# A change to a kernel

A Trainium2 kernel in raw Bass. Each change is traced through the code before it is run; then its result is given, and at the end why.

## The inputs

From the reference program:

~~~python
kernel_name = 'mk_xattn_seq_d1_seqx_r4_582dd6'
~~~

The reference program's inputs, by name, type and shape:

~~~text
x: float32 [8, 256, 1024]
ctx_4096: float32 [8, 256, 1024]
L0_xattn_Wq: float32 [1024, 1024]
L0_xattn_Aq: float32 [1024, 16]
L0_xattn_Bq: float32 [16, 1024]
L0_xattn_Wk: float32 [1024, 256]
L0_xattn_Ak: float32 [1024, 16]
L0_xattn_Bk: float32 [16, 256]
L0_xattn_Wv: float32 [1024, 256]
L0_xattn_Av: float32 [1024, 16]
L0_xattn_Bv: float32 [16, 256]
L0_xattn_Wo: float32 [1024, 1024]
L0_xattn_Ao: float32 [1024, 16]
L0_xattn_Bo: float32 [16, 1024]
~~~

## The kernel

This version passes the check below. Parts that the changes do not touch are left out, as marked.

~~~python
from contextlib import ExitStack
import concourse.bass as bass
from concourse import mybir
P = 128
NB = 8
S = 256
D = 1024
KT = D // P
HD = 32
NG = 8
GH = 4
KV = NG * HD
R = 4
LORA_SCALE = 2.0
SCORE_SCALE = float(HD) ** -0.5
SLOTS = 4 * NG
AHEAD = 2
NORM_AHEAD = 1
FIRST = 3
GROUP_MM = 3 * KT
FILL = 9
DMA = 16
F32 = mybir.dt.float32
F32R = mybir.dt.float32r
ALU = mybir.AluOpType
ACT = mybir.ActivationFunctionType
AXIS = mybir.AxisListType.X
PROLOGUE = [("k", 0, 0), ("k", 1, 0), ("v", 0, 0), ("v", 1, 0), ("q", 0, 0), ("q", 1, 0),
            ("q", 2, 0), ("q", 3, 0)]
PRO_Q = 4
BODY = [("q", 4, 0), ("q", 5, 0), ("k", 0, 1), ("q", 6, 0), ("q", 7, 0), ("k", 1, 1),
        ("q", 0, 1), ("q", 1, 1), ("v", 0, 1), ("v", 1, 1), ("q", 2, 1), ("q", 3, 1)]
LAST = [g for g in BODY if g[2] == 0]
PRO = len(PROLOGUE)
PER = len(BODY)
SPLITS_PER = sum(g[0] != "v" for g in BODY)
SPLITS_PRO = sum(g[0] != "v" for g in PROLOGUE)
assert PER * GROUP_MM == SLOTS * FILL
FOLD_KV, FOLD_Q, FOLD_O = 0, KT, 3 * KT
FOLDS = 5 * KT
WARM_UP = 48
OUT_SLOT = SLOTS - 4
Q3_EARLY, Q3_SLOT = 16, 4
W_RING = 6
KB = S // 32
def xattn(nc, xt, ct, xn, wq, wkv, wo, a4, b4kv, b4q, b4o, out):
    with ExitStack() as ctx:
        def sb(name, shape, dt):
            return ctx.enter_context(nc.sbuf_tensor(name, shape, dt))
        def sem(name):
            return ctx.enter_context(nc.semaphore(name))
        w_hl = [sb("w_hi", [P, KT, D], F32R), sb("w_lo", [P, KT, D], F32R)]
        wkv_hl = [sb("wkv_hi", [P, KT, 2 * KV], F32R), sb("wkv_lo", [P, KT, 2 * KV], F32R)]
        x_hl = [sb("x_hi", [P, KT, S], F32R), sb("x_lo", [P, KT, S], F32R)]
        c_hl = [sb("c_hi", [P, KT, S], F32R), sb("c_lo", [P, KT, S], F32R)]
        raw = sb("raw", [P, 4, 2 * S], F32)
        q_stage = sb("q_stage", [P, 2, 2, S], F32R)
        k_stage = sb("k_stage", [P, 2, 2, S], F32R)
        q_stack = sb("q_stack", [P, 2, GH, S], F32R)
        k_stack = sb("k_stack", [P, NG, S], F32R)
        v_stage = sb("v_stage", [P, 2, KV], F32)
        v_rep = sb("v_rep", [P, KB, KV], F32)
        probs = sb("probs", [P, 4, 2, S], F32)
        turned_p = sb("turned_p", [P, 2, 4, 2, KB, 32], F32)
        neg_max = sb("neg_max", [P, 4, 2], F32)
        sums = sb("sums", [P, 4, 2], F32)
        rsums = sb("rsums", [P, 4, 2], F32)
        ctx_stage = sb("ctx_stage", [P, 2, S], F32)
        ident = sb("ident", [P, P], F32)
        half_ident = sb("half_ident", [P, P], F32)
        lora = sb("lora", [P, 2, D], F32R)
        w_sum = sb("w_sum", [P, 2, 512], F32)
        probs_flat = probs[:].rearrange("p a b c -> p (a b c)")
        pt_flat = turned_p[:].rearrange("p a c h k q -> p (a c h k q)")
        lora_kv_a = q_stack[:].rearrange("p a b c -> p (a b c)")
        lora_kv_b = k_stack[:].rearrange("p a b -> p (a b)")
        w_raw = [pt_flat[:, 512 * i:512 * (i + 1)] for i in range(W_RING)]
        w_raw_o = [raw[:, i, :] for i in range(4)]
        b_kv_raw = pt_flat[:, 3072:3584]
        lora_stack = [(probs_flat[:, 0:2 * D], b_kv_raw, lora_kv_a[:, 0:2 * D],
                       lora_kv_b[:, 0:2 * KV], 3)] + [
            (probs_flat[:, 0:D], probs_flat[:, D:2 * D], lora[:, 0, :], lora[:, 1, :], 2)] * 2
        ctx_raw = [pt_flat[:, 2048 * i:2048 * (i + 1)].rearrange("p (g n) -> p g n", g=NG)
                   for i in (1, 0)]
        o_parts = (c_hl, x_hl)
        x_rows = [probs_flat[:, D * i:D * (i + 1)] for i in range(2)]
        out_rows = [raw[:, 2 * i:2 * i + 2, :].rearrange("p a b -> p (a b)") for i in range(2)]
        banks = ctx.enter_context(nc.psum_tensor("banks", [P, 8, 512], F32))
        score_bank = [banks[:, i, :] for i in range(2)]
        ctx_bank = [banks[:, 2 + i, :] for i in range(4)]
        out_bank = [banks[:, i, :] for i in (0, 6, 1, 7, 2, 3, 4, 5)]
        proj_bank = [banks[:, 6 + i, :] for i in range(2)]
        q_dram = nc.dram_tensor("q_parts", [4, 2, P, S], F32, kind="Internal").ap()
        k_dram = nc.dram_tensor("k_parts", [2, 2, P, S], F32, kind="Internal").ap()
        v_dram = nc.dram_tensor("v_rows", [S, KV], F32, kind="Internal").ap()
        ctx_dram = nc.dram_tensor("context", [NB, NG, P, S], F32, kind="Internal").ap()
        raw_in = [sem(f"raw_in{i}") for i in range(4)]
        w_in = [sem(f"w_in{i}") for i in range(W_RING)]
        wo_in = [sem(f"wo_in{i}") for i in range(4)]
# ... lines 100 to 104 left out
        v_stored = sem("v_stored")
        v_in = [sem(f"v_in{i}") for i in range(2)]
        ctx_stored = [sem(f"ctx_stored{i}") for i in range(2)]
        ctx_in = [sem(f"ctx_in{i}") for i in range(2)]
        rows_in = [sem(f"rows_in{i}") for i in range(2)]
        out_stored = [sem(f"out_stored{i}") for i in range(2)]
        sp_waits = sem("sp_waits")
        ident_zero = sem("ident_zero")
        ident_ready = sem("ident_ready")
        lora_hi = sem("lora_hi")
        lora_hi_a = sem("lora_hi_a")
        lora_hi_act = sem("lora_hi_act")
        lora_ready = sem("lora_ready")
        lora_b_ready = sem("lora_b_ready")
        fold_mm = sem("fold_mm")
        w_summed = sem("w_summed")
        w_hi_done = sem("w_hi_done")
        w_lo_dve = sem("w_lo_dve")
        w_lo_pool = sem("w_lo_pool")
# ... lines 124 to 128 left out
        proj_hi = sem("proj_hi")
        proj_out = sem("proj_out")
        scores_mm = sem("scores_mm")
        max_done = sem("max_done")
        exp_done = sem("exp_done")
        turned = sem("turned")
        pe_waits = sem("pe_waits")
        rsum_done = sem("rsum_done")
        norm_done = sem("norm_done")
        ctx_mm = sem("ctx_mm")
        ctx_done = sem("ctx_done")
        o_hi_done = sem("o_hi_done")
        o_ready = sem("o_ready")
        o_mm = sem("o_mm")
        o_out = sem("o_out")
        block = ctx.enter_context(nc.Block())
        def split_number(i, n):
            return n * SPLITS_PER + (SPLITS_PRO + sum(g[0] != "v" for g in BODY[:i]))
        def end_slot(i):
            return FIRST + (GROUP_MM * (i + 1) - 1) // FILL
        def fold_tile(f):
            return divmod(f - FOLD_Q, 2) if f < FOLD_O else ((f - FOLD_O) % KT, (f - FOLD_O) // KT)
        def w_raw_of(f):
            return w_raw[f % W_RING] if f < FOLD_O else w_raw_o[f % 4]
        def stack_ready(engine, n):
            engine.wait_ge(lora_ready, n + 1)
            engine.wait_ge(lora_b_ready, 2 * n + 2)
        def w_landed(f):
            if f < FOLD_O:
                return w_in[f % W_RING], DMA * (f // W_RING + 1)
            return wo_in[f % 4], DMA * ((f - FOLD_O) // 4 + 1)
        def pe_adds(f):
            return f % 2 == 0 if f < FOLD_O else f < FOLD_O + KT
        def sums_to(f):
            return sum(not pe_adds(i) for i in range(f + 1))
        def adds_to(f):
            return sum(pe_adds(i) for i in range(f + 1))
        def sum_of(f):
            return w_sum[:, (sums_to(f) - 1) % 2, :]
        def lows_done(engine, f):
            engine.wait_ge(w_lo_dve, adds_to(f))
            if sums_to(f):
                engine.wait_ge(w_lo_pool, sums_to(f))
        def fold_bank(f):
            return banks[:, f % 4, :] if f < FOLD_O else proj_bank[f % 2]
        def w_piece(f, part):
            if f < FOLD_Q:
                return wkv_hl[part][:, f, :]
            kt, half = fold_tile(f)
            return w_hl[part][:, kt, 512 * half:512 * (half + 1)]
        def fold_chunks(s):
            early = (16, 17, 19, 20, 21, 23, 24, 25)
            if s in early:
                return [FOLD_O + early.index(s)]
            return [FOLD_O + KT + 2 * (s - OUT_SLOT) + i for i in range(2)] if OUT_SLOT <= s < SLOTS else []
        def ctx_count(contexts):
            return contexts + 2
        def evicted(contexts):
            return contexts + 1
        @block.sync
        def _(sp):
            def wait(semaphore, value):
                sp.wait_ge(semaphore, value)
                if not isinstance(value, int):
                    sp.sem_inc(sp_waits, 1)
            def load_inputs(src, b, j):
                sp.dma_start(raw[:, j, :], src[b, :, 2 * S * j:2 * S * (j + 1)]).then_inc(raw_in[j], DMA)
            def load_w(f):
# ... lines 197 to 202 left out
                if before >= (0 if f < FOLD_O else FOLD_O):
                    if pe_adds(before):
                        wait(fold_mm, before + 1)
                    else:
                        wait(w_summed, sums_to(before))
                sp.dma_start(w_raw_of(f), src).then_inc(w_landed(f)[0], DMA)
            def stack_q(g, fills_of_stage, scores_before):
                wait(q_stored[g % 2], fills_of_stage * DMA)
                if scores_before is not None:
                    wait(scores_mm, scores_before)
                for r, part in enumerate((0, 1, 0)):
                    sp.dma_start(q_stack[HD * r:HD * (r + 1), g % 2].bitcast(F32),
                                 q_dram[g % 4, part].rearrange("(c p) n -> p c n", c=GH)).then_inc(q_stacked[g % 2], DMA)
            def load_ctx(v, i):
                sp.dma_start(ctx_raw[i], ctx_dram[v].rearrange("g p n -> p g n")).then_inc(ctx_in[i], DMA)
            def send_q(g, count):
                wait(proj_out, count)
                sp.dma_start(q_dram[g % 4].rearrange("h p n -> p h n"),
                             q_stage[:, g % 2].bitcast(F32)).then_inc(q_stored[g % 2], DMA)
            def send_v(count):
                wait(proj_out, count)
                sp.dma_start(v_dram.rearrange("(i p) n -> p i n", i=2), v_stage[:]).then_inc(v_stored, DMA)
            def load_v(m, fills, contexts):
                cols = slice(P * m, P * (m + 1))
                wait(v_stored, fills * DMA)
                if contexts is not None:
                    wait(ctx_mm, ctx_count(contexts))
                for r in range(4):
                    sp.dma_start(v_rep[32 * r:32 * (r + 1), :, cols],
                                 v_dram[:, cols].rearrange("(k p) n -> p k n", p=32)).then_inc(v_in[m], DMA)
            def send_k(m, count):
                wait(proj_out, count)
                sp.dma_start(k_dram[m].rearrange("h p n -> p h n"),
                             k_stage[:, m].bitcast(F32)).then_inc(k_stored[m], DMA)
            def stack_k(m, fills, scores_before):
                wait(k_stored[m], fills * DMA)
                if scores_before is not None:
                    wait(scores_mm, scores_before)
                for r, part in enumerate((0, 0, 1)):
                    sp.dma_start(k_stack[HD * r:HD * (r + 1), 4 * m:4 * m + 4].bitcast(F32),
                                 k_dram[m, part].rearrange("(c p) n -> p c n", c=4)).then_inc(k_stacked[m], DMA)
            for i in range(2):
# ... lines 245 to 257 left out
            for j in range(4):
                wait(c_ready, j + 1)
                load_inputs(xt, 0, j)
            for f in range(FOLD_Q + 4, FOLD_Q + W_RING):
# ... lines 262 to 281 left out
            def body(b, last):
# ... lines 283 to 287 left out
                def store_ctx(g):
                    wait(ctx_done, unit0 + evicted(g + 1))
                    sp.dma_start(ctx_dram[b, g], ctx_stage[:, g % 2]).then_inc(ctx_stored[g % 2], DMA)
                def send(i):
                    kind, g, _ = BODY[i] if not last else LAST[i]
                    if kind == "q":
                        send_q(g, group0 + (i + 1))
                    else:
                        send_k(g, group0 + (i + 1))
                pos = {g: i for i, g in enumerate(LAST if last else BODY)}
                for j in range(4):
                    wait(x_ready, b * 4 + (j + 1))
                    if not last:
                        load_inputs(ct, b + 1, j)
# ... lines 302 to 312 left out
                for j in range(4):
                    wait(c_ready, b * 4 + (j + 5))
                    if not last:
                        load_inputs(xt, b + 1, j)
# ... lines 317 to 324 left out
                if last:
                    send(pos["q", 7, 0])
                    stack_q(6, fills + 4, score0 + 20)
                    for g, loads in ((3, 2), (None, 2), (4, 1), (5, 3), (6, 2), (7, 2)):
                        for _ in range(loads):
                            load_w(next(late_w))
                        if g is None:
                            stack_q(7, fills + 4, score0 + 24)
                        else:
                            store_ctx(g)
                        if g == 6:
                            wait(ctx_mm, ctx_count(NB * NG - 1))
                            for i in range(2):
                                wait(ctx_stored[i], DMA * (1 + 2 * NG // 2))
                            load_ctx(1, 1)
                    return
                stack_k(0, b + 2, score0 + 16)
                send(pos["q", 6, 0])
                store_ctx(3)
                stack_q(6, fills + 4, score0 + 20)
                send(pos["q", 7, 0])
# ... lines 346 to 360 left out
                stack_q(2, fills + 6, score0 + 36)
            with sp.Fori(0, NB - 1) as b:
                body(b, False)
            body(NB - 1, True)
            def load_rows(v, h):
                sp.dma_start(x_rows[h], xn[v, P * h:P * (h + 1), :]).then_inc(rows_in[h], DMA)
            wait(turned, NB * SLOTS)
            for h in range(2):
                load_rows(0, h)
            wait(ctx_mm, ctx_count(NB * NG))
            load_ctx(2, 0)
            for i in range(2):
                wait(ctx_stored[i], DMA * (1 + NB * NG // 2))
            def out_batch(v, i, more_ctx, more_rows):
                if more_ctx:
                    wait(o_ready, v + 1)
                    load_ctx(v + 3, 1 - i)
                for h in range(2):
                    if not more_rows and h == 1:
                        for half in range(2):
                            cols = slice(512 * half, 512 * (half + 1))
                            wait(o_out, v * 4 + (3 + half))
                            sp.dma_start(out[v, P:2 * P, cols], out_rows[h][:, cols]).then_inc(out_stored[h], DMA)
                        continue
                    wait(o_out, v * 4 + (2 * h + 2))
                    sp.dma_start(out[v, P * h:P * (h + 1), :], out_rows[h]).then_inc(out_stored[h], DMA)
                    if more_rows:
# ... lines 388 to 393 left out
            for h in range(2):
                wait(out_stored[h], DMA * (NB + 1 + h))
        @block.gpsimd
        def _(pool):
            for i, (tile, value) in enumerate(((ident, 1.0), (half_ident, 0.5))):
                nc.gpsimd.memset(tile[:], 0.0).then_inc(ident_zero, 1)
                pool.wait_ge(ident_zero, i + 1)
                nc.gpsimd.affine_select(out=tile[:], in_=tile[:], compare_op=ALU.not_equal, fill=value,
                                        base=0, pattern=[[-1, P]],
                                        channel_multiplier=1).then_inc(ident_ready, 1)
            def c_low(j, count):
                cols = [t[:, 2 * j:2 * j + 2, :].rearrange("p a b -> p (a b)") for t in c_hl]
                pool.wait_ge(c_hi_done, count)
                nc.gpsimd.tensor_tensor(cols[1], raw[:, j, :], cols[0], ALU.subtract).then_inc(c_ready, 1)
            def w_low(f):
                pool.wait_ge(w_hi_done, f + 1)
                nc.gpsimd.tensor_tensor(w_piece(f, 1), sum_of(f), w_piece(f, 0),
                                        ALU.subtract).then_inc(w_lo_pool, 1)
            def stack_b_lows(n, before, count):
                pool.wait_ge(lora_hi, n + 1)
                pool.wait_ge(before, count)
                _, b_raw, _, b_dst, _ = lora_stack[n]
                for i, rows in enumerate((slice(32, 64), slice(96, 128))):
                    nc.gpsimd.tensor_tensor(b_dst[rows], b_raw[rows], b_dst[rows],
                                            ALU.subtract).then_inc(lora_b_ready, 1)
                    pool.wait_ge(lora_b_ready, 2 * n + i + 1)
            stack_b_lows(0, ident_ready, 2)
            for f in range(1, FOLD_Q, 2):
                w_low(f)
            stack_b_lows(1, w_lo_pool, sums_to(FOLD_Q - 1))
            for f in range(FOLD_Q + 1, FOLD_O, 2):
                w_low(f)
            stack_b_lows(2, w_lo_pool, sums_to(FOLD_O - 1))
            def normalize(m, c):
                pool.wait_ge(rsum_done, m + 1)
                nc.gpsimd.tensor_tensor(probs[:, c], probs[:, c],
                                        rsums[:, c, :].unsqueeze(2).broadcast_to([P, 2, S]),
                                        ALU.mult).then_inc(norm_done, 1)
            def slot(b, s, last):
                if 5 <= s < 9:
                    j = s - 5
                    c_low(j, b * 4 + (j + 5))
                if not (last and s + NORM_AHEAD >= SLOTS):
                    normalize(b * SLOTS + (s + NORM_AHEAD), (s + NORM_AHEAD) % 4)
                if last:
                    for f in fold_chunks(s):
                        if not pe_adds(f):
                            w_low(f)
# ... lines 442 to 449 left out
        def _(act):
            def high(parts, j, done, fills):
                act.wait_ge(raw_in[j], fills * DMA)
                nc.scalar.activation(parts[0][:, 2 * j:2 * j + 2, :].rearrange("p a b -> p (a b)"),
                                     raw[:, j, :], ACT.Copy).then_inc(done, 1)
            def w_high(f):
                if pe_adds(f):
                    act.wait_ge(fold_mm, f + 1)
                    nc.scalar.activation(w_piece(f, 0), fold_bank(f), ACT.Copy,
                                         scale=LORA_SCALE).then_inc(w_hi_done, 1)
                else:
                    act.wait_ge(w_summed, sums_to(f))
                    nc.scalar.activation(w_piece(f, 0), sum_of(f), ACT.Copy).then_inc(w_hi_done, 1)
            def proj_high(kind, i, bank, group_id, stored):
                act.wait_ge(proj_mm, group_id + 1)
                if kind == "q":
                    if stored is not None:
                        act.wait_ge(q_stored[i % 2], stored)
                    nc.scalar.activation(q_stage[:, i % 2, 0, :], proj_bank[bank][:, 0:S],
                                         ACT.Copy).then_inc(proj_hi, 1)
                else:
                    if stored is not None:
                        act.wait_ge(k_stored[i], stored)
                    nc.scalar.activation(k_stage[:, i, 0, :], proj_bank[bank][:, 0:S],
                                         ACT.Copy, scale=-SCORE_SCALE).then_inc(proj_hi, 1)
            def exps(m, c):
                act.wait_ge(max_done, m + 1)
                for h in range(2):
                    last = nc.scalar.activation(
                        probs[:, c, h, :], score_bank[c % 2][:, S * h:S * (h + 1)], ACT.Exp,
                        bias=neg_max[:, c, h:h + 1], scale=-1.0, accum_out=sums[:, c, h:h + 1])
                last.then_inc(exp_done, 1)
            def build_stack(n):
                a_raw, _, a_dst, _, loads = lora_stack[n]
                half = a_raw.shape[1] // 2
                act.wait_ge(lora_in[n], DMA * loads)
                if n == 2:
                    act.wait_ge(fold_mm, FOLD_O)
                nc.scalar.activation(a_dst[:, half:], a_raw[:, half:], ACT.Copy).then_inc(lora_hi_act, 1)
            build_stack(0)
            for j in range(2):
# ... lines 491 to 509 left out
            def slot(b, s, last, prologue=False):
                n = b * SLOTS
                unit = s // 4
                c = s % 4
                if s == FIRST:
                    proj_high("q", 3, (PRO - 1) % 2, b * PER + (PRO - 1), (b * 4 + 1) * DMA)
                groups = [] if prologue else (LAST if last else BODY)
                for i, (kind, gi, nxt) in enumerate(groups):
                    if end_slot(i) + 1 == s and kind != "v":
                        fills = b * 4 + (4 * nxt + gi // 2) if kind == "q" else b + 1
                        proj_high(kind, gi, i % 2, b * PER + (PRO + i), fills * DMA)
                if not (last and s + AHEAD >= SLOTS):
                    if s + AHEAD >= 4:
                        act.wait_ge(turned, n + (s + AHEAD - 3))
                    exps(n + (s + AHEAD), (s + AHEAD) % 4)
                if c == 1 and not prologue:
                    u = unit - 1
                    act.wait_ge(ctx_mm, b * NG + ctx_count(u + 1))
                    act.wait_ge(ctx_stored[u % 2], b * (4 * DMA) + DMA * (u // 2 + 1))
                    nc.scalar.activation(
                        ctx_stage[:, u % 2, :].rearrange("p (a r q) -> p r a q", a=2, r=4),
                        banks[:, 2:6, 0:64].rearrange("p r (a q) -> p r a q", a=2),
                        ACT.Copy).then_inc(ctx_done, 1)
                if last:
                    for f in fold_chunks(s):
                        w_high(f)
                if not prologue and s in (4, 5):
                    for j in (2 * (s - 4), 2 * (s - 4) + 1):
                        act.wait_ge(proj_mm, b * PER + PRO)
                        high(c_hl, j, c_hi_done, b * 2 + 3)
                if not prologue and not last and s in (16, 17):
                    for j in (2 * (s - 16), 2 * (s - 16) + 1):
                        act.wait_ge(proj_mm, b * PER + (PRO + BODY.index(("q", 7, 0)) + 1))
                        high(x_hl, j, x_hi_done, b * 2 + 4)
            for s in range(FIRST):
                slot(0, s, False, True)
            with act.Fori(0, NB - 1) as b:
                for s in range(FIRST, FIRST + SLOTS):
                    slot(b, s, False)
            for s in range(FIRST, SLOTS + 2):
                slot(NB - 1, s, True)
            def o_high(i, fills):
                act.wait_ge(ctx_in[i], fills * DMA)
                nc.scalar.activation(o_parts[i][0][:], ctx_raw[i], ACT.Copy).then_inc(o_hi_done, 1)
            o_high(1, 1)
            with act.Fori(1, NB // 2) as pair:
                for i in range(2):
                    act.wait_ge(o_mm, pair * 8 + (4 * i - 4))
                    o_high(i, pair + i)
        @block.vector
        def _(dve):
            def build_stack(n):
                a_raw, b_raw, a_dst, b_dst, loads = lora_stack[n]
                half = a_raw.shape[1] // 2
                dve.wait_ge(lora_in[n], DMA * loads)
                if n == 2:
                    dve.wait_ge(fold_mm, FOLD_O)
                nc.vector.tensor_copy(b_dst, b_raw).then_inc(lora_hi, 1)
                nc.vector.tensor_copy(a_dst[:, 0:half], a_raw[:, 0:half]).then_inc(lora_hi_a, 1)
                dve.wait_ge(lora_hi_a, n + 1)
                dve.wait_ge(lora_hi_act, n + 1)
                nc.vector.tensor_tensor(a_dst[64:128], a_raw[64:128], a_dst[64:128],
                                        ALU.subtract).then_inc(lora_ready, 1)
            def w_total(f):
                dve.wait_ge(fold_mm, f + 1)
                dve.wait_ge(*w_landed(f))
                if sums_to(f) > 2:
                    dve.wait_ge(w_lo_pool, sums_to(f) - 2)
                nc.vector.scalar_tensor_tensor(
                    out=sum_of(f), in0=fold_bank(f), scalar=LORA_SCALE, in1=w_raw_of(f),
                    op0=ALU.mult, op1=ALU.add).then_inc(w_summed, 1)
            def w_low(f):
                dve.wait_ge(w_hi_done, f + 1)
                nc.vector.scalar_tensor_tensor(
                    out=w_piece(f, 1), in0=fold_bank(f), scalar=LORA_SCALE, in1=w_piece(f, 0),
                    op0=ALU.mult, op1=ALU.subtract).then_inc(w_lo_dve, 1)
            def proj_low(kind, i, bank, group_id, splits, stored):
                src = proj_bank[bank][:, 0:S]
                if kind == "v":
                    dve.wait_ge(proj_mm, group_id + 1)
                    if stored is not None:
                        dve.wait_ge(v_stored, stored)
                    nc.vector.tensor_copy(v_stage[:, i, :], src).then_inc(proj_out, 1)
                elif kind == "k":
                    dve.wait_ge(proj_hi, splits)
                    nc.vector.scalar_tensor_tensor(
                        out=k_stage[:, i, 1, :], in0=src, scalar=-SCORE_SCALE, in1=k_stage[:, i, 0, :],
                        op0=ALU.mult, op1=ALU.subtract).then_inc(proj_out, 1)
                else:
                    dve.wait_ge(proj_hi, splits)
                    nc.vector.tensor_tensor(q_stage[:, i % 2, 1, :], src, q_stage[:, i % 2, 0, :],
                                            ALU.subtract).then_inc(proj_out, 1)
            def row_max(m, c):
                dve.wait_ge(scores_mm, m + 1)
                nc.vector.tensor_reduce(out=neg_max[:, c, :],
                                        in_=score_bank[c % 2].rearrange("p (h t) -> p h t", h=2),
                                        axis=AXIS, op=ALU.min).then_inc(max_done, 1)
            def input_low(parts, j, hi_done, ready, count):
                cols = [t[:, 2 * j:2 * j + 2, :].rearrange("p a b -> p (a b)") for t in parts]
                dve.wait_ge(hi_done, count)
                nc.vector.tensor_tensor(cols[1], raw[:, j, :], cols[0], ALU.subtract).then_inc(ready, 1)
            build_stack(0)
            for f in range(0, FOLD_O, 2):
                if f == FOLD_Q:
                    build_stack(1)
                    for m in range(2):
                        proj_low("k", m, m, m, m + 1, None)
                    for j in range(4):
                        input_low(x_hl, j, x_hi_done, x_ready, j + 1)
                if f == 0:
                    for j in range(2):
# ... lines 621 to 632 left out
            def reciprocal(m, c):
                dve.wait_ge(exp_done, m + 1)
                nc.vector.reciprocal(rsums[:, c, :], sums[:, c, :]).then_inc(rsum_done, 1)
            for m in range(AHEAD):
                row_max(m, m)
            for m in range(NORM_AHEAD):
                reciprocal(m, m)
            def slot(b, s, last, prologue=False):
                n = b * SLOTS
                unit, c = s // 4, s % 4
                if not (last and s + AHEAD >= SLOTS):
                    row_max(n + (s + AHEAD), (s + AHEAD) % 4)
                if not (last and s + NORM_AHEAD >= SLOTS):
                    reciprocal(n + (s + NORM_AHEAD), (s + NORM_AHEAD) % 4)
                if not (last and s >= SLOTS):
                    dve.wait_ge(norm_done, n + (s + 1))
                    if c == 0 and not prologue:
                        dve.wait_ge(ctx_mm, b * NG + ctx_count(unit - 1))
                    nc.vector.transpose(turned_p[:, unit % 2, c].rearrange("p h k q -> p (h k q)"),
                                        probs[:, c].rearrange("p h t -> p (h t)")).then_inc(turned, 1)
                if s in (17, 18, 19, 20) and not last:
                    input_low(x_hl, s - 17, x_hi_done, x_ready, b * 4 + (s - 17 + 5))
                if prologue:
                    return
                if s == FIRST:
                    proj_low("q", 3, (PRO - 1) % 2, b * PER + (PRO - 1), b * SPLITS_PER + SPLITS_PRO, None)
                if last:
                    for f in fold_chunks(s - 1):
                        if pe_adds(f):
                            w_low(f)
                    for f in fold_chunks(s):
                        if not pe_adds(f):
                            w_total(f)
                for i, (kind, gi, nxt) in enumerate(LAST if last else BODY):
                    if end_slot(i) + 1 == s:
                        proj_low(kind, gi, i % 2, b * PER + (PRO + i),
                                 split_number(i + 1, b) if kind != "v" and not last else
                                 b * SPLITS_PER + (SPLITS_PRO + i + 1),
                                 b * DMA + DMA)
# ... lines 672 to 680 left out
            def o_low(i, count):
                dve.wait_ge(o_hi_done, count)
                nc.vector.tensor_tensor(o_parts[i][1][:], ctx_raw[i], o_parts[i][0][:],
                                        ALU.subtract).then_inc(o_ready, 1)
            def rows_out(v, i):
                for h in range(2):
                    dve.wait_ge(rows_in[h], v * DMA + DMA)
                    dve.wait_ge(out_stored[h], v * DMA + DMA)
                    for half in range(2):
                        dve.wait_ge(o_mm, v * 4 + ((1, 3), (3, 4))[h][half])
                        cols = slice(512 * half, 512 * (half + 1))
                        nc.vector.tensor_tensor(out_rows[h][:, cols], out_bank[4 * i + 2 * h + half],
                                                x_rows[h][:, cols], ALU.add).then_inc(o_out, 1)
# ... lines 694 to 701 left out
        def _(pe):
            def fold_mms(f):
                before = f - (4 if f < FOLD_O else 2)
                if before >= (0 if f < FOLD_O else FOLD_O):
                    if pe_adds(before):
                        pe.wait_ge(w_lo_dve, adds_to(before))
                    else:
                        pe.wait_ge(w_summed, sums_to(before))
                bank = fold_bank(f)
                if pe_adds(f):
                    pe.wait_ge(*w_landed(f))
                if f < FOLD_Q:
                    pieces = [(slice(KV * i, KV * (i + 1)), lora_kv_a[:, D * i + P * f:D * i + P * (f + 1)],
                               lora_kv_b[:, KV * i:KV * (i + 1)]) for i in range(2)]
                else:
                    kt, half = fold_tile(f)
                    pieces = [(slice(0, 512), lora[:, 0, P * kt:P * (kt + 1)],
                               lora[:, 1, 512 * half:512 * (half + 1)])]
                for cols, a, b in pieces:
                    if pe_adds(f):
                        nc.tensor.matmul(bank[:, cols], half_ident[:], w_raw_of(f)[:, cols],
                                         start=True, stop=False)
                    last = nc.tensor.matmul(bank[:, cols], a, b, start=not pe_adds(f), stop=True)
                last.then_inc(fold_mm, 1)
# ... lines 726 to 738 left out
            def inputs_ready(kind, i, k, batches):
                if i == 0 and kind in "qk" and k % 6 == 0:
                    pe.wait_ge(x_ready if kind == "q" else c_ready, batches * 4 + (k // 6 + 1))
            def scores(m, g, c):
                qh, hp = c // 2, c % 2
                for h in range(2):
                    head = 2 * hp + h
                    last = nc.tensor.matmul(
                        score_bank[c % 2][:, S * h:S * (h + 1)],
                        q_stack[0:3 * HD, g % 2, head, P * qh:P * (qh + 1)],
                        k_stack[0:3 * HD, g, :], start=True, stop=True)
                last.then_inc(scores_mm, 1)
            def stacks_ready(b, g):
                pe.wait_ge(q_stacked[g % 2], b * (12 * DMA) + 3 * DMA * (g // 2 + 1))
                if g % 4 == 0:
                    pe.wait_ge(k_stacked[g // 4], b * (3 * DMA) + 3 * DMA)
            def context(b, u):
                pe.wait_ge(turned, b * SLOTS + (4 * u + 4))
                pe.wait_ge(ctx_done, b * NG + evicted(u))
                if u % 4 == 0:
                    pe.wait_ge(v_in[u // 4], b * (4 * DMA) + 4 * DMA)
                pe.sem_inc(pe_waits, 1)
                for k in range(KB):
                    for h in range(GH):
                        for r in range(4):
                            rows = slice(32 * r, 32 * (r + 1))
                            moving = turned_p[rows, u % 2].rearrange("p (a g) h k q -> p k g h a q", a=2)
                            last = nc.tensor.matmul(
                                ctx_bank[r][HD * h:HD * (h + 1), 0:64],
                                v_rep[rows, k, HD * u:HD * (u + 1)], moving[:, k, h // 2, h % 2],
                                start=(k == 0), stop=(k == KB - 1), tile_position=(32 * r, HD * h))
                last.then_inc(ctx_mm, 1)
            def out_step(i, qh, half, k):
                kt, product = divmod(k, 3)
                w_part, t_part = ((0, 0), (0, 1), (1, 0))[product]
                mm = nc.tensor.matmul(
                    out_bank[4 * i + 2 * qh + half], o_parts[i][t_part][:, kt, P * qh:P * (qh + 1)],
                    w_hl[w_part][:, kt, 512 * half:512 * (half + 1)],
                    start=(k == 0), stop=(k == GROUP_MM - 1))
                if k == GROUP_MM - 1:
                    mm.then_inc(o_mm, 1)
            pe.sem_inc(ctx_mm, ctx_count(0))
            pe.wait_ge(ident_ready, 1)
            with pe.Fori(0, WARM_UP // 8) as _:
                for _ in range(8):
                    nc.tensor.transpose(proj_bank[0][:, 0:P], ident[:], ident[:])
            pe.wait_ge(ident_ready, 2)
            stack_ready(pe, 0)
            for f in range(FOLD_Q):
                fold_mms(f)
            for j, (kind, i, _) in enumerate(PROLOGUE):
                if j == PRO_Q:
                    stack_ready(pe, 1)
                    for f in range(FOLD_Q, FOLD_O):
                        fold_mms(f)
                if j == PRO - 1:
                    stacks_ready(0, 0)
# ... lines 796 to 806 left out
            def slot(b, s, last, prologue=False):
                n = b * SLOTS
                unit, c = s // 4, s % 4
                if not (last and s + AHEAD >= SLOTS):
                    nxt, turn = divmod(s + AHEAD, 4)
                    if turn == 0:
                        if nxt < NG:
                            stacks_ready(b, nxt)
                        else:
                            stacks_ready(b + 1, nxt % NG)
                    pe.wait_ge(exp_done, n + (s + 1))
                    scores(n + (s + AHEAD), nxt % NG, turn)
                if prologue:
                    done = Q3_EARLY + Q3_SLOT * s
                    for k in range(done, min(done + Q3_SLOT, GROUP_MM)):
                        group_step("q", 3, (PRO - 1) % 2, k)
                    return
                groups = LAST if last else BODY
                for k in range(FILL * (s - FIRST), FILL * (s - FIRST + 1)):
                    j, step = divmod(k, GROUP_MM)
                    if j >= len(groups):
                        break
                    kind, i, nx = groups[j]
                    if step == 0:
                        pe.wait_ge(proj_out, b * PER + (PRO + j - 1))
                    if nx:
                        inputs_ready(kind, i, step, b + 1)
                    group_step(kind, i, j % 2, step)
                if last:
                    for f in fold_chunks(s):
                        if f == FOLD_O:
                            pe.wait_ge(proj_out, b * PER + (PRO + len(LAST)))
                        fold_mms(f)
                if c == 0 and not (last and s == SLOTS):
                    context(b, unit - 1)
            for s in range(FIRST):
                slot(0, s, False, True)
            with pe.Fori(0, NB - 1) as b:
                for s in range(FIRST, FIRST + SLOTS):
                    slot(b, s, False)
            for s in range(FIRST, SLOTS):
                slot(NB - 1, s, True)
            pe.wait_ge(c_ready, 4 * NB + 4)
            lows_done(pe, FOLD_O + KT - 1)
            pe.wait_ge(exp_done, NB * SLOTS)
            for k in range(GROUP_MM):
                out_step(0, 0, 0, k)
            context(NB - 1, NG - 1)
            for k in range(GROUP_MM):
                out_step(0, 1, 0, k)
            lows_done(pe, FOLDS - 1)
            for qh in range(2):
                for k in range(GROUP_MM):
                    out_step(0, qh, 1, k)
            def out_batch(v, i, first):
                pe.wait_ge(o_ready, v)
                for qh in range(2):
                    for half in range(2):
                        if not first:
                            pe.wait_ge(o_out, v * 4 + (2 * qh + half - 7))
                        for k in range(GROUP_MM):
                            out_step(i, qh, half, k)
            pe.wait_ge(ctx_done, evicted(NB * NG))
            out_batch(1, 1, True)
            with pe.Fori(1, NB // 2) as pair:
                for i in range(2):
                    out_batch(pair * 2 + i, i, False)
def kernel(**inputs):
# ... lines 875 to 877 left out
    def w(name):
        return np.asarray(inputs["L0_xattn_" + name])
    def by_columns(a):
        a = np.asarray(a).transpose(0, 2, 1).reshape(NB, KT, P, S)
        return a.transpose(0, 2, 1, 3).reshape(NB, P, KT * S)
    def stacked(a):
        t = np.zeros((R, P // R, a.shape[1]), a.dtype)
        t[:, :a.shape[0]] = a
        return t.reshape(P, a.shape[1])
# ... lines 887 to 902 left out
    args = [nc.dram_tensor(n, a.shape, mybir.dt.from_np(a.dtype), kind="ExternalInput").ap()
            for n, a in arrays.items()]
    out = nc.dram_tensor("out", (NB, S, D), F32, kind="ExternalOutput").ap()
# ... lines 906 to 909 left out
~~~

## The check

Each version is built for the chip and then run in the instruction-level simulator with its race detector on. The run must end, and the outputs must be finite and agree with the reference within bounds. A version can fail by a data race, a semaphore race, a deadlock, NaN or inf, wrong values, a read of memory that it has not written, or a refusal by the build. The simulator fills memory that was never written with NaN and refuses most reads of bytes that still belong to an earlier tile.

## Change 1, to the kernel above

~~~diff
--- before.py
+++ after.py
@@ -66,6 +66,8 @@
         sums = sb("sums", [P, 4, 2], F32)
         rsums = sb("rsums", [P, 4, 2], F32)
         ctx_stage = sb("ctx_stage", [P, 2, S], F32)
+        parts = sb("parts", [P, 4, S], F32)
+        pick = sb("pick", [P, HD], F32)
         ident = sb("ident", [P, P], F32)
         half_ident = sb("half_ident", [P, P], F32)
         lora = sb("lora", [P, 2, D], F32R)
@@ -87,7 +89,8 @@
         out_rows = [raw[:, 2 * i:2 * i + 2, :].rearrange("p a b -> p (a b)") for i in range(2)]
         banks = ctx.enter_context(nc.psum_tensor("banks", [P, 8, 512], F32))
         score_bank = [banks[:, i, :] for i in range(2)]
-        ctx_bank = [banks[:, 2 + i, :] for i in range(4)]
+        part_bank = [banks[:, 2 + i, 0:S] for i in range(4)]
+        ctx_bank = banks[:, 2, S:2 * S]
         out_bank = [banks[:, i, :] for i in (0, 6, 1, 7, 2, 3, 4, 5)]
         proj_bank = [banks[:, 6 + i, :] for i in range(2)]
         q_dram = nc.dram_tensor("q_parts", [4, 2, P, S], F32, kind="Internal").ap()
@@ -111,6 +114,7 @@
         sp_waits = sem("sp_waits")
         ident_zero = sem("ident_zero")
         ident_ready = sem("ident_ready")
+        pick_ready = sem("pick_ready")
         lora_hi = sem("lora_hi")
         lora_hi_a = sem("lora_hi_a")
         lora_hi_act = sem("lora_hi_act")
@@ -135,6 +139,8 @@
         pe_waits = sem("pe_waits")
         rsum_done = sem("rsum_done")
         norm_done = sem("norm_done")
+        parts_mm = sem("parts_mm")
+        parts_done = sem("parts_done")
         ctx_mm = sem("ctx_mm")
         ctx_done = sem("ctx_done")
         o_hi_done = sem("o_hi_done")
@@ -181,8 +187,8 @@
             if s in early:
                 return [FOLD_O + early.index(s)]
             return [FOLD_O + KT + 2 * (s - OUT_SLOT) + i for i in range(2)] if OUT_SLOT <= s < SLOTS else []
-        def ctx_count(contexts):
-            return contexts + 2
+        def parts_count(units):
+            return units + 2
         def evicted(contexts):
             return contexts + 1
         @block.sync
@@ -226,7 +232,7 @@
                 cols = slice(P * m, P * (m + 1))
                 wait(v_stored, fills * DMA)
                 if contexts is not None:
-                    wait(ctx_mm, ctx_count(contexts))
+                    wait(parts_mm, parts_count(contexts))
                 for r in range(4):
                     sp.dma_start(v_rep[32 * r:32 * (r + 1), :, cols],
                                  v_dram[:, cols].rearrange("(k p) n -> p k n", p=32)).then_inc(v_in[m], DMA)
@@ -333,7 +339,7 @@
                         else:
                             store_ctx(g)
                         if g == 6:
-                            wait(ctx_mm, ctx_count(NB * NG - 1))
+                            wait(parts_mm, parts_count(NB * NG - 1))
                             for i in range(2):
                                 wait(ctx_stored[i], DMA * (1 + 2 * NG // 2))
                             load_ctx(1, 1)
@@ -367,7 +373,7 @@
             wait(turned, NB * SLOTS)
             for h in range(2):
                 load_rows(0, h)
-            wait(ctx_mm, ctx_count(NB * NG))
+            wait(parts_mm, parts_count(NB * NG))
             load_ctx(2, 0)
             for i in range(2):
                 wait(ctx_stored[i], DMA * (1 + NB * NG // 2))
@@ -523,13 +529,13 @@
                         act.wait_ge(turned, n + (s + AHEAD - 3))
                     exps(n + (s + AHEAD), (s + AHEAD) % 4)
                 if c == 1 and not prologue:
+                    act.wait_ge(parts_mm, b * NG + parts_count(unit))
+                    nc.scalar.activation(parts[:], banks[:, 2:6, 0:S], ACT.Copy).then_inc(parts_done, 1)
+                if c == 2 and s >= 6:
                     u = unit - 1
-                    act.wait_ge(ctx_mm, b * NG + ctx_count(u + 1))
+                    act.wait_ge(ctx_mm, b * NG + (u + 1))
                     act.wait_ge(ctx_stored[u % 2], b * (4 * DMA) + DMA * (u // 2 + 1))
-                    nc.scalar.activation(
-                        ctx_stage[:, u % 2, :].rearrange("p (a r q) -> p r a q", a=2, r=4),
-                        banks[:, 2:6, 0:64].rearrange("p r (a q) -> p r a q", a=2),
-                        ACT.Copy).then_inc(ctx_done, 1)
+                    nc.scalar.activation(ctx_stage[:, u % 2, :], ctx_bank, ACT.Copy).then_inc(ctx_done, 1)
                 if last:
                     for f in fold_chunks(s):
                         w_high(f)
@@ -546,7 +552,7 @@
             with act.Fori(0, NB - 1) as b:
                 for s in range(FIRST, FIRST + SLOTS):
                     slot(b, s, False)
-            for s in range(FIRST, SLOTS + 2):
+            for s in range(FIRST, SLOTS + 3):
                 slot(NB - 1, s, True)
             def o_high(i, fills):
                 act.wait_ge(ctx_in[i], fills * DMA)
@@ -608,6 +614,10 @@
                 cols = [t[:, 2 * j:2 * j + 2, :].rearrange("p a b -> p (a b)") for t in parts]
                 dve.wait_ge(hi_done, count)
                 nc.vector.tensor_tensor(cols[1], raw[:, j, :], cols[0], ALU.subtract).then_inc(ready, 1)
+            dve.wait_ge(ident_ready, 1)
+            for r in range(4):
+                nc.vector.tensor_copy(pick[32 * r:32 * (r + 1), :],
+                                      ident[32 * r:32 * (r + 1), 32 * r:32 * (r + 1)]).then_inc(pick_ready, 1)
             build_stack(0)
             for f in range(0, FOLD_O, 2):
                 if f == FOLD_Q:
@@ -647,7 +657,7 @@
                 if not (last and s >= SLOTS):
                     dve.wait_ge(norm_done, n + (s + 1))
                     if c == 0 and not prologue:
-                        dve.wait_ge(ctx_mm, b * NG + ctx_count(unit - 1))
+                        dve.wait_ge(parts_mm, b * NG + parts_count(unit - 1))
                     nc.vector.transpose(turned_p[:, unit % 2, c].rearrange("p h k q -> p (h k q)"),
                                         probs[:, c].rearrange("p h t -> p (h t)")).then_inc(turned, 1)
                 if s in (17, 18, 19, 20) and not last:
@@ -752,21 +762,29 @@
                 pe.wait_ge(q_stacked[g % 2], b * (12 * DMA) + 3 * DMA * (g // 2 + 1))
                 if g % 4 == 0:
                     pe.wait_ge(k_stacked[g // 4], b * (3 * DMA) + 3 * DMA)
-            def context(b, u):
+            def context_parts(b, u):
                 pe.wait_ge(turned, b * SLOTS + (4 * u + 4))
                 pe.wait_ge(ctx_done, b * NG + evicted(u))
                 if u % 4 == 0:
                     pe.wait_ge(v_in[u // 4], b * (4 * DMA) + 4 * DMA)
                 pe.sem_inc(pe_waits, 1)
-                for k in range(KB):
-                    for h in range(GH):
+                for turn in range(KB // 4):
+                    for j in range(4):
                         for r in range(4):
                             rows = slice(32 * r, 32 * (r + 1))
-                            moving = turned_p[rows, u % 2].rearrange("p (a g) h k q -> p k g h a q", a=2)
                             last = nc.tensor.matmul(
-                                ctx_bank[r][HD * h:HD * (h + 1), 0:64],
-                                v_rep[rows, k, HD * u:HD * (u + 1)], moving[:, k, h // 2, h % 2],
-                                start=(k == 0), stop=(k == KB - 1), tile_position=(32 * r, HD * h))
+                                part_bank[r][HD * j:HD * (j + 1), :],
+                                v_rep[rows, 4 * turn + j, HD * u:HD * (u + 1)],
+                                turned_p[rows, u % 2].rearrange("p c h k q -> p k (c h) q")[:, 4 * turn + j],
+                                start=(turn == 0), stop=(turn == KB // 4 - 1), tile_position=(32 * r, HD * j))
+                last.then_inc(parts_mm, 1)
+            def context(b, u):
+                pe.wait_ge(parts_done, b * NG + (u + 1))
+                pe.sem_inc(pe_waits, 1)
+                for h in range(GH):
+                    moving = parts[:].rearrange("p r (a h q) -> p h a r q", a=2, h=GH)
+                    last = nc.tensor.matmul(ctx_bank[HD * h:HD * (h + 1), :], pick[:], moving[:, h],
+                                            start=True, stop=True, tile_position=(0, HD * h))
                 last.then_inc(ctx_mm, 1)
             def out_step(i, qh, half, k):
                 kt, product = divmod(k, 3)
@@ -777,12 +795,13 @@
                     start=(k == 0), stop=(k == GROUP_MM - 1))
                 if k == GROUP_MM - 1:
                     mm.then_inc(o_mm, 1)
-            pe.sem_inc(ctx_mm, ctx_count(0))
+            pe.sem_inc(parts_mm, parts_count(0))
             pe.wait_ge(ident_ready, 1)
             with pe.Fori(0, WARM_UP // 8) as _:
                 for _ in range(8):
                     nc.tensor.transpose(proj_bank[0][:, 0:P], ident[:], ident[:])
             pe.wait_ge(ident_ready, 2)
+            pe.wait_ge(pick_ready, 4)
             stack_ready(pe, 0)
             for f in range(FOLD_Q):
                 fold_mms(f)
@@ -837,7 +856,9 @@
                         if f == FOLD_O:
                             pe.wait_ge(proj_out, b * PER + (PRO + len(LAST)))
                         fold_mms(f)
-                if c == 0 and not (last and s == SLOTS):
+                if c == 0:
+                    context_parts(b, unit - 1)
+                if c == 2 and s >= 6:
                     context(b, unit - 1)
             for s in range(FIRST):
                 slot(0, s, False, True)
@@ -851,9 +872,10 @@
             pe.wait_ge(exp_done, NB * SLOTS)
             for k in range(GROUP_MM):
                 out_step(0, 0, 0, k)
-            context(NB - 1, NG - 1)
+            context_parts(NB - 1, NG - 1)
             for k in range(GROUP_MM):
                 out_step(0, 1, 0, k)
+            context(NB - 1, NG - 1)
             lows_done(pe, FOLDS - 1)
             for qh in range(2):
                 for k in range(GROUP_MM):
~~~

### Trace

1. The hunks in order.
 - Adds SBUF `parts` [P,4,S] and `pick` [P,HD], both F32.
 - `part_bank[r]` is banks 2–5, columns 0:256; `ctx_bank` is bank 2, columns 256:512.
 - Adds semaphores `pick_ready`, `parts_mm`, `parts_done`; `ctx_count` becomes `parts_count`, still +2.
 - SP: `load_v`, the wait at g == 6 and the wait before `load_ctx(2, 0)` move to `parts_mm`.
 - ACT: a `parts` copy at c == 1, an eviction at c == 2 with s >= 6; the last loop runs to SLOTS+3.
 - DVE: four copies build `pick`; the transpose waits on `parts_mm`.
 - PE: `context` splits into `context_parts` (c == 0) and `context` (c == 2); the initial increment moves to `parts_mm`; a `pick_ready` wait is added; the tail places the two halves separately.

2. Is the arithmetic the same? A 32×32-block transpose leaves query block r on rows 32r and keys of block k along those rows. `context_parts` puts, for k = 4·turn+j, a product in bank 2+r, partitions 32j..32j+31, with 8·32 = 256 columns ordered (c h q). Since c = 2·qh+hp and head = 2·hp+h, this is (qh, head, q). Turn 1 adds k = 4..7. `(c h)` merges, since c steps 512 and h steps 256.
 `pick[32r+d, d'] ` is 1 where d = d', so contracting 128 partitions sums over j. For each head the moving view is (a, r, q), 2·4·32 = 256, into 32 partitions. `ctx_stage` formerly held "(a r q)"; a plain copy now gives the same order. The values agree.

3. Operands. Both matmuls are F32 on both sides. The moving view in `context` has three free dims, within the four-dim operand the Trainium skill describes (SBUF page). Outputs take 256 fp32 columns, inside one bank, at partitions 32j or 32h, matching the tile columns. `pick` source and destination start at the same partition. `parts` is a parameter in `high` and `input_low`, but `slot` sees the outer tensor.

4. Can `start=True` wipe an open sum? The Trainium skill's PSUM page says it clears a whole bank on the quadrants written. In `context_parts` each (bank 2+r, quadrant j) has one start at turn 0 and one addition at turn 1, with nothing else in that pair. `context` shares bank 2, but waits `parts_done`, so the sums are already copied; clearing bits leaves data alone. Row tile r has its own bank, so row tiles never meet in a bank.

5. Collisions and reuse, unit 0 of b = 0. PE s=4 brings `parts_mm` to 3. ACT s=5 waits parts_count(1) = 3, copies, `parts_done` = 1. PE s=6 waits 1, writes bank 2, `ctx_mm` = 1. ACT s=6 waits 1 and evicts. PE s=8 waits `ctx_done >= 0 + evicted(1)` = 2 before touching bank 2 again. (The first `ctx_done` increment that evicted() presumes lies in a left-out line; that convention is unchanged.)
 Does ACT at s=9 overwrite `parts` under PE? ACT waited on `ctx_mm` at s=6 earlier in its own stream, so `context(0)` has finished.
 Fold readers of banks 2–3 precede the first parts write: `turned` comes from DVE after its folds, and even folds wait on ACT's `w_hi_done`.

6. Counts. A body runs s = 3..34: parts at 4..32, copies at 5..33, contexts and evictions at 6..34, eight each. The prologue's s=2 is excluded by s >= 6. A middle trip b = 3, u = 2: copy waits 24+5 = 29 = 2+27 parts units; eviction waits `ctx_mm` 27. The last PE loop does u = 0..6, the tail does u = 7. ACT s=33 waits 56+10 = 66 = 2+64; s=34 waits 64. `ctx_done` ends at 65, which the out phase awaits before banks 2–5 are rewritten.

7. The transposed probabilities in `turned_p` and the values in `v_rep` are now read only by `context_parts`, so their release waits rightly use `parts_mm`. `load_ctx(1, 1)` covers `turned_p` half 0; parts_count(63) = 65 includes u = 6, the last even unit.

8. Does the later eviction close a cycle? ACT slot 6 does `exps(8)` before its wait, so PE slots 7 and 8 get `exp_done`. Projection copies also precede the eviction inside a slot; PE group j waits on a copy at least one slot back.
 Last batch: SP holds loads 14 and 15 of `wo` behind `store_ctx(6)`, ACT slot 30. That needs PE slot 30, whose folds 12 and 13 wait `w_summed` of 10 and 11, done by DVE slot 29. Loads 14 and 15 are used at DVE slot 31, and `w_high(12)` follows ACT's eviction without PE slot 31. No cycle. In the tail PE issues parts, bank-1 work, then context, while ACT slot 33 needs only the parts.

9. SP's printed order has `store_ctx(3)` before `stack_q(6)`: ACT slot 18, while PE needs that stack at slot 22. If a left-out line put `store_ctx(7)` before the next `stack_q(1)`, slot 34 would wait on itself; body lines 346–360 are unseen. The printed pattern would place it before `stack_q(2)`, needed only 4 slots later.

10. First reads. `pick` waits on `ident_ready` 1, which the first affine_select raises with no dependence on DVE; PE waits `pick_ready` 4. All four quadrants, banks and 256 columns of the parts are written before the copy; all four heads before eviction. Nothing unwritten is read.

11. Space per partition. w 65536, wkv 32768, x and c 32768, raw 8192, stages 8192, stacks 16384, v_stage 2048, v_rep 8192, probs 8192, turned_p 16384, statistics 96, ctx_stage 2048, identities 1024, lora 8192, w_sum 4096: 214112 bytes. Adding 4096 + 128 gives 218336. The page's usual 208 KiB, 212992, is already exceeded by the passing version, so the descriptor scratch cannot be fully reserved here. Against 224 KiB, 229376, there are 11040 bytes left. The constructor is in a left-out line.

12. Weighing: no printed line yields a fault. The riskiest new access is `context` writing bank 2 beside the parts; `pe.wait_ge(parts_done, ...)` and the next unit's `ctx_done` wait close it. Remaining doubt is unseen SP order and the SBUF limit. The forecast is a pass.

Verdict before the run: it passes the check (chance of passing: 84 in 100).

### Result

The version passed the check. It also gave the right result on a Trainium2 chip.

## Why change 1 passed

A near version failed with a data race:

~~~text
RaceCondition: Serialization hazard (Pool instruction with Q7 core 2 reading SBUF partitions 32-47 then Pool instruction with Q7 core 0 reading SBUF partitions 32-47): the earlier instruction is Pool instruction #9 and engine Pool is only synchronized with Pool instructions through #8 when the current instruction issues; two Q7 cores both reading, or both writing, the same 16 SBUF partitions at the same time can corrupt data and hang the Pool engine (seen on trn2 hardware). Make the Pool engine wait for the earlier instruction's completion before it issues the current one.
Earlier instruction:
[cut]
~~~

From that version to this one:

~~~diff
--- before.py
+++ after.py
@@ -424,8 +424,4 @@
                                             ALU.subtract).then_inc(lora_b_ready, 1)
                     pool.wait_ge(lora_b_ready, 2 * n + i + 1)
-            pool.wait_ge(ident_ready, 1)
-            for r in range(4):
-                nc.gpsimd.tensor_copy(pick[32 * r:32 * (r + 1), :],
-                                      ident[32 * r:32 * (r + 1), 32 * r:32 * (r + 1)]).then_inc(pick_ready, 1)
             stack_b_lows(0, ident_ready, 2)
             for f in range(1, FOLD_Q, 2):
@@ -619,4 +615,8 @@
                 dve.wait_ge(hi_done, count)
                 nc.vector.tensor_tensor(cols[1], raw[:, j, :], cols[0], ALU.subtract).then_inc(ready, 1)
+            dve.wait_ge(ident_ready, 1)
+            for r in range(4):
+                nc.vector.tensor_copy(pick[32 * r:32 * (r + 1), :],
+                                      ident[32 * r:32 * (r + 1), 32 * r:32 * (r + 1)]).then_inc(pick_ready, 1)
             build_stack(0)
             for f in range(0, FOLD_O, 2):
~~~

The place most easily broken is the construction of `pick`. In this version Vector does it: `dve.wait_ge(ident_ready, 1)` orders the four `tensor_copy` reads after the `affine_select` that fills `ident`, and `pe.wait_ge(pick_ready, 4)` holds PE until all four are done.

The near version put the same copies on Pool behind `pool.wait_ge(ident_ready, 1)`. That wait covers only the first `affine_select`; the second, on `half_ident`, raises `ident_ready` to 2 and could still be running. It starts at partition 0, so core 2 reads partitions 32-47. The copy with r = 1 starts at partition 32, so its core 0 reads 32-47. The message does not name the operands, but no other pair fits: the `memset` calls read nothing, `ident_ready` 1 covers the first `affine_select`, the copy with r = 0 stays on partitions 0-31, and `stack_b_lows` waits for `ident_ready` 2.

The deciding rule comes from the message: two Q7 cores must not both read, or both write, the same 16 partitions at once. The Trainium skill's GPSIMD page supports its basis, that consecutive Pool instructions are no barrier between cores, though its warning concerns stale reads.

Pool's remaining printed instructions that start at partition 32 or 96 are in `stack_b_lows`. In its first call, `stack_b_lows(0, ident_ready, 2)`, `pool.wait_ge(before, count)` covers both `affine_select` instructions; in the two later calls it covers every earlier `w_low` on Pool. The pass and the chip result agree.

The trace in hindsight. Step 10 decided the point nearest the near failure: it tied `pick` to `ident_ready` 1 and `pick_ready` 4, but did not ask what building it on Pool would need. Steps 2 to 6 closed the new PSUM and semaphore paths; recounted, `parts_mm` reaches 66, `ctx_mm` 64, `ctx_done` 65, and the space sum is 218336 of 229376 bytes. Step 5 leaned on a left-out first `ctx_done` increment, step 8 on the left-out start of `late_w`, step 9 on unseen SP order and step 11 on the unseen constructor. The result settles the open doubts of steps 9 and 11: the order does not hang and the build finds space.

To carry over. When small copies starting at different partitions are placed on Pool, check that a wait or an explicit drain on Pool covers every earlier Pool instruction in which a different Q7 core and the copy's core both read, or both write, the same 16 partitions, not only the one that produced the source.
